# A change to a kernel

A Trainium2 kernel in raw Bass. Each change is traced through the code before it is run; then its result is given, and at the end why.

## The inputs

The reference program's inputs, by name, type and shape:

~~~text
x: float32 [2, 512, 128]
ctx_1024: float32 [2, 32, 128]
mask_BxS2_bf1: bool [2, 32]
g_xattn: float32 [1]
g_ffn: float32 [1]
L0_xattn_ln_x_g: float32 [128]
L0_xattn_ln_x_b: float32 [128]
L0_xattn_ln_l_g: float32 [128]
L0_xattn_ln_l_b: float32 [128]
L0_xattn_qn_g: float32 [64]
L0_xattn_kn_g: float32 [64]
L0_xattn_Wq: float32 [128, 1024]
L0_xattn_Wkv: float32 [128, 2048]
L0_xattn_Wout: float32 [1024, 128]
L0_xattn_bout: float32 [128]
L0_ffn_kernel_router_DE: float32 [128, 8]
L0_ffn_kernel_gating_EDF: float32 [8, 128, 256]
L0_ffn_kernel_up_EDF: float32 [8, 128, 256]
L0_ffn_kernel_down_EFD: float32 [8, 256, 128]
~~~

## The kernel

This version passes the check below. Parts that the changes do not touch are left out, as marked.

~~~python
from contextlib import ExitStack
import concourse.bass as bass
from concourse import mybir
P = 128
F32 = mybir.dt.float32
F32R = mybir.dt.float32r
F16 = mybir.dt.float16
BF16 = mybir.dt.bfloat16
U8 = mybir.dt.uint8
ALU = mybir.AluOpType
ACT = mybir.ActivationFunctionType
AX_X = mybir.AxisListType.X
LN_EPS = 1e-5
RMS_EPS = 1e-8
V_SCALE = 32.0
MASKED = 1e30
def flamingo_gated_block(nc, x, ctx_in, mask, g_xattn, g_ffn, ln_x_g, ln_x_b, ln_l_g, ln_l_b, qn_g, kn_g,
                         Wq, Wkv, Wout, bout, router, w_gate, w_up, w_down, out):
    B, N, D = x.shape
    C = ctx_in.shape[1]
    DH = qn_g.shape[0]
    INNER = Wq.shape[1]
    H = INNER // DH
    HG = 4
    NG = H // HG
    GC = HG * DH
    QT = N // P
    T = B * QT
    KEYS = N + C
    UNIT = QT * HG
    UNITS = B * NG
    ITEMS = UNITS * UNIT
    PER = B * UNIT
    KSTEPS = HG + 1
    TILES = QT + 1
    E, _, F = w_gate.shape
    FC = F // P
    W3 = 3 * GC
    with ExitStack() as ctx:
        def sb(name, shape, dt):
            return ctx.enter_context(nc.sbuf_tensor(name, shape, dt))
        def ps(name, shape, dt):
            return ctx.enter_context(nc.psum_tensor(name, shape, dt))
        def sem(name):
            return ctx.enter_context(nc.semaphore(name))
        scores = [ps(f"scores{k}", [P, 1024], F32) for k in range(2)]
        turned = ps("turned", [P, 512], F32)
        attn_o = ps("attn_o", [P, 512], F32)
        proj_qk = ps("proj_qk", [P, 512], F32)
        proj_v = ps("proj_v", [P, 512], F32)
        x_sb = sb("x_sb", [P, T, D], F32)
        ctx_sb = sb("ctx_sb", [B * C, D], F32)
        gains = sb("gains", [P, 4], F32)
        head_gains = sb("head_gains", [P, 2, DH], F32)
# ... lines 55 to 58 left out
        mask_u8 = sb("mask_u8", [1, B * C], U8)
# ... lines 60 to 83 left out
        LNW = B * N + (B - 1) * C + P
        lnT_hi = sb("lnT_hi", [P, LNW], F32R)
        lnT_lo = sb("lnT_lo", [P, LNW], F32R)
        squares = [sb(f"squares{k}", [P, 512], F32) for k in range(2)]
# ... lines 88 to 101 left out
        NM, SUMS, RAW, SPLIT = 4, 4, 4, 4
# ... lines 103 to 128 left out
        x_in, ctx_inn, gains_in = sem("x_in"), sem("ctx_inn"), sem("gains_in")
# ... lines 130 to 133 left out
        head_gain_ok = sem("head_gain_ok")
        whi_ok, wlo_ok = sem("whi_ok"), sem("wlo_ok")
        bn_ok, var_ok, lnl_ok, lne_ok, newton = sem("bn_ok"), sem("var_ok"), sem("lnl_ok"), sem("lne_ok"), sem("newton")
        z_ok, zT_ok, lnT_ok, lnhi_ok, lnlo_ok = sem("z_ok"), sem("zT_ok"), sem("lnT_ok"), sem("lnhi_ok"), sem("lnlo_ok")
        qk_mm, sq_ok, ss_ok, ms_ok, rl_ok, re_ok = (sem(n) for n in
                                                   ("qk_mm", "sq_ok", "ss_ok", "ms_ok", "rl_ok", "re_ok"))
        rms_step, norm_ok, gain_ok, qkhi_ok, qklo_ok = (sem(n) for n in
                                                        ("rms_step", "norm_ok", "gain_ok", "qkhi_ok", "qklo_ok"))
        qkT_ok, qkst_ok, v_mm, vhi_ok, vlo_ok = (sem(n) for n in ("qkT_ok", "qkst_ok", "v_mm", "vhi_ok", "vlo_ok"))
# ... lines 143 to 156 left out
        def need(eng, s, i, per, c):
            if isinstance(i, int):
                if per * i + c > 0:
                    eng.wait_ge(s, per * i + c)
            else:
                eng.wait_ge(s, i * per + max(c, 1))
        FIRST = 9
        QK_SLOT = [-7, -4, -1, 2, 5]
        V_SLOT = [2, 5, 8, 11, 14]
        T_SLOT = [s + 7 for s in QK_SLOT]
        def is_item(i, n):
            return not isinstance(i, int) or 0 <= PER * i + n < ITEMS
        def units_at(i, n):
            for u, s in ((n // UNIT + 1, n % UNIT), (n // UNIT + 2, n % UNIT - UNIT)):
                if s >= QK_SLOT[0] and (not isinstance(i, int) or 0 <= B * i + u < UNITS):
                    yield u, s
        def tiles_at(i, n, slots, lag):
            for u, s in units_at(i, n):
                for t, at in enumerate(slots):
                    if at + lag == s:
                        yield u, t, TILES * u + t
        def run_slots(eng, slot):
            for n in range(QK_SLOT[0] - UNIT, FIRST):
                slot(0, n)
            with eng.Fori(0, NG - 1) as i:
                for n in range(FIRST, FIRST + PER):
                    slot(i, n)
            for n in range(FIRST, PER + 8):
                slot(NG - 1, n)
        def rows_cols(t):
            return (C, GC) if t == 0 else (P, 0)
        def steps_of(i, n):
            k = KSTEPS * (n // HG) + n % HG
            if n % HG == 0 and is_item(i, n - 1):
                yield k - 1, True
            if is_item(i, n):
                yield k, False
        KP = KSTEPS * PER // HG
        TP = TILES * B
        GP = PER // HG
        CH_B0A, CH_CTX, CH_B0B, CH_B1A, CH_B1B, CH_2A, CH_2B = range(7)
        CHAIN_ROWS = [P, B * C, P, P, P, P, P]
        CHAIN_COLS = [QT, 1, QT, QT, QT, QT, QT]
        XPER = 2 * B * FC
        XFIRST = 6
        XSLOTS = E * B * FC
        def is_slot(i, n):
            return not isinstance(i, int) or 0 <= XPER * i + n < XSLOTS
        def run_expert_slots(eng, slot):
            for n in range(-2, XFIRST):
                slot(0, n)
            with eng.Fori(0, E // 2 - 1) as i:
                for n in range(XFIRST, XFIRST + XPER):
                    slot(i, n)
            for n in range(XFIRST, XPER + 4):
                slot(E // 2 - 1, n)
        def expert_of(n):
            return n // 4, (n % 4) // FC, n % FC
        block = ctx.enter_context(nc.Block())
        @block.sync
        def _(sp):
            x_v = x.rearrange("b (t p) d -> p (b t) d", p=P)
            sp.dma_start(x_sb[:, 0:QT, :], x_v[:, 0:QT, :]).then_inc(x_in, 16)
            wq_v = Wq.rearrange("d (g c) -> d g c", g=NG)
            wkv_v = Wkv.rearrange("d (k g c) -> d k g c", k=2, g=NG)
            w_v = wqkv[:, :].rearrange("p (g k c) -> p g k c", g=NG, k=3)
            sp.dma_start(w_v[:, 0, 0, :], wq_v[:, 0, :]).then_inc(w0_in, 16)
            sp.dma_start(w_v[:, 0, 1:3, :], wkv_v[:, :, 0, :]).then_inc(w0_in, 16)
            sp.dma_start(x_sb[:, QT:T, :], x_v[:, QT:T, :]).then_inc(x_in2, 16)
            sp.dma_start(w_v[:, 1:NG, 0, :], wq_v[:, 1:NG, :]).then_inc(w_in, 16)
            sp.dma_start(w_v[:, 1:NG, 1, :], wkv_v[:, 0, 1:NG, :]).then_inc(w_in, 16)
            sp.dma_start(w_v[:, 1:NG, 2, :], wkv_v[:, 1, 1:NG, :]).then_inc(w_in, 16)
            sp.dma_start(bout_b[:, :], bout.partition_broadcast(P)).then_inc(rest_in, 16)
            sp.dma_start(wr[:, :], router).then_inc(rest_in, 16)
            sp.dma_start(wout[:, :, :], Wout.rearrange("(c p) d -> p c d", p=P)).then_inc(rest_in, 16)
            sp.dma_start(wg[:, :].rearrange("p (e f) -> p e f", e=E), w_gate.rearrange("e d f -> d e f")).then_inc(moe_in, 16)
            sp.dma_start(wu[:, :].rearrange("p (e f) -> p e f", e=E), w_up.rearrange("e d f -> d e f")).then_inc(moe_in, 16)
            sp.dma_start(wd[:, :].rearrange("p (e c d) -> p e c d", e=E, c=FC),
                         w_down.rearrange("e (c p) d -> p e c d", p=P)).then_inc(moe_in, 16)
            def slot(i, n):
                for u, t, tau in tiles_at(i, n, V_SLOT, 1):
                    if t == 0:
                        if isinstance(i, int):
                            need(sp, vlo_ok, i, TP, tau + 1)
                        else:
                            need(sp, o_ok, i, GP, QT * (u - 1))
                        for h in range(HG):
                            sp.dma_start(
                                v_bd[u % B][C * h:C * (h + 1), :, DH * h:DH * (h + 1)],
                                v_ctx[u % B][:, h, :, :]).then_inc(vbd_ok, 16)
                for u, t, tau in tiles_at(i, n, T_SLOT, 1):
                    if t == TILES - 1:
                        need(sp, qkst_ok, i, TP, tau + 1)
                        sp.dma_start(k_sw[u % B][0:DH, :, :], k_st[u % B][DH:P, :, :]).then_inc(ksw_ok, 16)
                        sp.dma_start(k_sw[u % B][DH:P, :, :], k_st[u % B][0:DH, :, :]).then_inc(ksw_ok, 16)
            sp.wait_ge(const_ok, 1)
            run_slots(sp, slot)
            out_v = out.rearrange("b (t p) d -> p (b t) d", p=P)
            for half in range(B):
                sp.wait_ge(y_ok, (E - 1) * B * QT + (half + 1) * QT)
                sp.dma_start(out_v[:, half * QT:(half + 1) * QT, :], x1[:, half * QT:(half + 1) * QT, :]).then_inc(out_ok, 16)
            sp.wait_ge(out_ok, 16 * B)
        @block.gpsimd
        def _(pool):
            nc.gpsimd.memset(ident[:, :], 0.0).then_inc(const_z, 1)
            nc.gpsimd.memset(ones_row[:, :], 1.0)
            for e in range(E):
                nc.gpsimd.memset(falling[:, e:e + 1], float(E - e))
            pool.wait_ge(const_z, 1)
            nc.gpsimd.affine_select(out=ident[:, :], in_=ident[:, :], compare_op=ALU.not_equal, fill=1.0, base=0,
                                    pattern=[[-1, P]], channel_multiplier=1).then_inc(ident_h_ok, 1)
            for part in (lnT_hi, lnT_lo):
                nc.gpsimd.memset(part[:, B * (N + C):LNW].bitcast(F32), 0.0)
            for k in range(2):
                nc.gpsimd.memset(qk_hl[k][:, :, :, :], 0.0)
            for k in range(B):
                last = nc.gpsimd.memset(v_bd[k][:, :, :], 0.0)
            last.then_inc(const_ok, 1)
            for g in range(NG):
                pool.wait_ge(whi_ok, g + 1)
                cols = slice(g * W3, (g + 1) * W3)
                nc.gpsimd.tensor_tensor(wqkv_lo[:, cols], wqkv[:, cols], wqkv_hi[:, cols].bitcast(F32),
                                        ALU.subtract).then_inc(wlo_ok, 1)
                if g == 0:
                    pool.wait_ge(head_gain_ok, 1)
            def slot(i, n):
                for u, t, tau in tiles_at(i, n, QK_SLOT, 3):
                    if t:
                        need(pool, norm_ok, i, TP, tau + 1)
                        q = qk[tau % 2][:, 0:GC].rearrange("p (h d) -> p h d", d=DH)
                        nc.gpsimd.tensor_tensor(q, q, head_gain[:, :].unsqueeze(1).broadcast_to([P, HG, DH]),
                                                ALU.mult).then_inc(gain_ok, 1)
                for u, t, tau in tiles_at(i, n, QK_SLOT, 5):
                    rows, c0 = rows_cols(t)
                    need(pool, qkhi_ok, i, TP, tau + 1)
                    hl = qk_hl[tau % 2]
                    nc.gpsimd.tensor_tensor(
                        hl[0:rows, c0 // DH:8, 1, :], qk[tau % 2][0:rows, c0:512].rearrange("p (h d) -> p h d", d=DH),
                        hl[0:rows, c0 // DH:8, 0, :], ALU.subtract).then_inc(qklo_ok, 1)
                for k, is_ctx in steps_of(i, n - 3):
                    w = P if is_ctx else 512
                    need(pool, phi_ok, i, KP, k + 1)
                    need(pool, pv_ok, i, KP, k + 1 - SPLIT)
                    nc.gpsimd.tensor_tensor(p_lo[k % SPLIT][:, 0:w], p_raw[k % RAW][:, 0:w], p_hi[k % SPLIT][:, 0:w],
                                            ALU.subtract).then_inc(plo_ok, 1)
            run_slots(pool, slot)
            def expert_slot(i, n):
                e, half, c = expert_of(n + 2)
                if (n + 2) % 4 == 0 and is_slot(i, n + 2):
                    need(pool, wsp_hi, i, 4, 2 * e + 2)
                    need(pool, u_mm, i, XPER, 4 * (e - 1))
                    for k, w in enumerate((wg, wu)):
                        nc.gpsimd.tensor_tensor(wgu_lo[e % 2][:, k * F:(k + 1) * F], w[:, bass.ds(i * (2 * F) + e * F, F)],
                                                wgu_hi[e % 2][:, k * F:(k + 1) * F].bitcast(F32),
                                                ALU.subtract).then_inc(wsp_lo, 1)
            run_expert_slots(pool, expert_slot)
        @block.scalar
        def _(act):
            act.dma_start(gates[:, 0:1], g_xattn.partition_broadcast(P)).then_inc(gates_in, 16)
            act.dma_start(gates[:, 1:2], g_ffn.partition_broadcast(P)).then_inc(gates_in, 16)
            act.dma_start(ctx_sb[:, :], ctx_in.rearrange("b c d -> (b c) d")).then_inc(ctx_inn, 16)
            for k, g in enumerate((ln_l_g, ln_l_b, ln_x_g, ln_x_b)):
                act.dma_start(gains[:, k:k + 1], g.unsqueeze(1)).then_inc(gains_in, 16)
            act.dma_start(head_gains[:, 0, :], qn_g.partition_broadcast(P)).then_inc(gains_in, 16)
            act.dma_start(head_gains[:, 1, :], kn_g.partition_broadcast(P)).then_inc(gains_in, 16)
            act.dma_start(mask_u8[:, :], mask.rearrange("b c -> (b c)").unsqueeze(0)).then_inc(gains_in, 16)
            act.wait_ge(gates_in, 32)
            nc.scalar.activation(gates_t[:, :], gates[:, :], ACT.Tanh).then_inc(gate_ok, 1)
            nc.scalar.preload_act_table_set("natural_log_exp_and_others")
            def rsqrt_start(c):
                r, n = CHAIN_ROWS[c], CHAIN_COLS[c]
                act.wait_ge(var_ok, c + 1)
                nc.scalar.activation(ln_l[0:r, c, 0:n], ln_v[0:r, c, 0:n], ACT.Ln).then_inc(lnl_ok, 1)
                act.wait_ge(lnl_ok, c + 1)
                nc.scalar.activation(ln_e[0:r, c, 0:n], ln_l[0:r, c, 0:n], ACT.Exp, scale=-0.5).then_inc(lne_ok, 1)
            def weights_hi(g):
                act.wait_ge(w0_in if g == 0 else w_in, 32 if g == 0 else 48)
                nc.scalar.copy(wqkv_hi[:, g * W3:(g + 1) * W3], wqkv[:, g * W3:(g + 1) * W3]).then_inc(whi_ok, 1)
            rsqrt_start(CH_B0A)
            rsqrt_start(CH_CTX)
            weights_hi(0)
            rsqrt_start(CH_B0B)
            rsqrt_start(CH_B1A)
            act.wait_ge(gains_in, 16 * 7)
            def with_gain(k, bank, cols, g):
                act.wait_ge(zT_ok, k + 1)
                w = cols.stop - cols.start
                nc.scalar.activation(lnT[:, cols], bank[:, 0:w], ACT.Identity, scale=gains[:, g:g + 1],
                                     bias=gains[:, g + 1:g + 2]).then_inc(lnT_ok, 1)
            with_gain(0, turned, slice(B * N, B * N + B * C), 2)
            with_gain(1, proj_qk, slice(0, N), 0)
            rsqrt_start(CH_B1B)
            weights_hi(1)
            with_gain(2, proj_v, slice(N, B * N), 0)
            weights_hi(2)
            weights_hi(3)
            def raw(i, k, w):
                need(act, pT_ok, i, KP, k + 1)
                need(act, plo_ok, i, KP, k + 1 - RAW)
                nc.scalar.copy(p_raw[k % RAW][:, 0:w], turned[:, 0:w]).then_inc(raw_ok, 1)
            def slot(i, n):
                rms = list(tiles_at(i, n, QK_SLOT, 2))
                m = n - 1
                if is_item(i, m):
                    g = m // HG
                    need(act, max_ok, i, PER, m + 1)
                    need(act, pT_ok, i, KP, KSTEPS * (g - 1))
                    need(act, o_ok, i, GP, g - SUMS + 1)
                    nc.scalar.activation(probs[g % 2][:, m % HG, :], scores[m % 2][:, 0:KEYS], ACT.Exp,
                                         bias=neg_max[:, m % NM:m % NM + 1],
                                         accum_out=sums[:, g % SUMS, m % HG:m % HG + 1]).then_inc(exp_ok, 1)
                for u, t, tau in rms:
                    rows, c0 = rows_cols(t)
                    need(act, ms_ok, i, TP, tau + 1)
                    nc.scalar.activation(rms_l[0:rows, tau % 2, c0 // DH:8], meansq[0:rows, tau % 2, c0 // DH:8],
                                         ACT.Ln).then_inc(rl_ok, 1)
                for u, t, tau in rms:
                    rows, c0 = rows_cols(t)
                    need(act, rl_ok, i, TP, tau + 1)
                    nc.scalar.activation(rms_e[0:rows, tau % 2, c0 // DH:8], rms_l[0:rows, tau % 2, c0 // DH:8],
                                         ACT.Exp, scale=-0.5).then_inc(re_ok, 1)
                steps = list(steps_of(i, n - 2))
                if steps and steps[0][1]:
                    raw(i, steps[0][0], P)
                for u, t, tau in tiles_at(i, n, V_SLOT, 0):
                    rows, _ = rows_cols(t)
                    need(act, v_mm, i, TP, tau + 1)
                    if t == 0:
                        need(act, vbd_ok, i, 16 * HG * B, 16 * HG * (u - 1))
                        o = v_ctx[u % B][:, :, 0, :]
                        p = proj_v[0:C, 0:GC].rearrange("p (h d) -> p h d", d=DH)
                    else:
                        need(act, pv_ok, i, KP, KSTEPS * QT * (u - 1) - 1)
                        o = v_hl[u % B][:, 0, t - 1, :]
                        p = proj_v[:, 0:GC]
                    nc.scalar.activation(o, p, ACT.Copy, scale=V_SCALE).then_inc(vhi_ok, 1)
                for u, t, tau in tiles_at(i, n, QK_SLOT, 1):
                    rows, c0 = rows_cols(t)
                    need(act, qk_mm, i, TP, tau + 1)
                    need(act, ss_ok, i, TP, tau - 1)
                    nc.scalar.activation(squares[tau % 2][0:rows, c0:512], proj_qk[0:rows, c0:512],
                                         ACT.Square).then_inc(sq_ok, 1)
                for u, t, tau in tiles_at(i, n, T_SLOT, 1):
                    need(act, qkT_ok, i, TP, tau + 1)
                    need(act, s_ok, i, PER, UNIT * (u - 1))
                    tr = proj_v[:, :].bitcast(F16)
                    if t == 0:
                        nc.scalar.copy(k_st[u % B][:, :, N:KEYS],
                                       tr[:, 512:1024].rearrange("p (h c) -> p h c", c=P)[:, :, 0:C]).then_inc(qkst_ok, 1)
                    else:
                        cols = slice((t - 1) * P, t * P)
                        nc.scalar.copy(q_st[u % B][:, :, cols], tr[:, 0:512].rearrange("p (h c) -> p h c", c=P))
                        nc.scalar.copy(k_st[u % B][:, :, cols],
                                       tr[:, 512:1024].rearrange("p (h c) -> p h c", c=P)).then_inc(qkst_ok, 1)
                if steps and not steps[-1][1]:
                    raw(i, steps[-1][0], 512)
            run_slots(act, slot)
            for t in range(T):
                act.wait_ge(oT_mm, t + 1)
                if t >= 2:
                    act.wait_ge(y_mm, t - 1)
                nc.scalar.copy(oT[t % 2][:, 0:512], scores[t % 2][:, 0:512]).then_inc(oTa_ok, 1)
            rsqrt_start(CH_2A)
            rsqrt_start(CH_2B)
            for b in range(B):
                act.wait_ge(z2T_ok, b + 1)
                nc.scalar.copy(x2T[:, b * N:(b + 1) * N], (turned, attn_o)[b][:, :]).then_inc(x2T_ok, 1)
                act.wait_ge(x2T_ok, b + 1)
                nc.scalar.copy(x2T_hi[:, b * N:(b + 1) * N], x2T[:, b * N:(b + 1) * N]).then_inc(x2hi_ok, 1)
# ... lines 426 to 430 left out
            def expert_slot(i, n):
                e, half, c = expert_of(n + 2)
                if (n + 2) % 4 == 0 and is_slot(i, n + 2):
                    need(act, u_mm, i, XPER, 4 * (e - 1))
                    for k, w in enumerate((wg, wu)):
                        nc.scalar.copy(wgu_hi[e % 2][:, k * F:(k + 1) * F],
                                       w[:, bass.ds(i * (2 * F) + e * F, F)]).then_inc(wsp_hi, 1)
                if is_slot(i, n):
                    need(act, g_mm, i, XPER, n + 1)
                    need(act, gt_ok, i, XPER, n - 1)
                    nc.scalar.activation(th[n % 2][:, :], scores[n % 2][:, 0:512], ACT.Tanh, scale=0.5).then_inc(th_ok, 1)
            run_expert_slots(act, expert_slot)
        @block.vector
        def _(dve):
            def norm_stats(k, rows, src):
                nc.vector.bn_stats(stats[0:rows, k, :], src).then_inc(bn_ok, 1)
            def norm_moments(k, rows, done):
                dve.wait_ge(bn_ok, done)
                return nc.vector.bn_aggr(moments[0:rows, k, :], stats[0:rows, k, :])
            step = [0]
            def link(ins):
                step[0] += 1
                ins.then_inc(newton, 1)
                dve.wait_ge(newton, step[0])
            def rsqrt_finish(c):
                r, n = CHAIN_ROWS[c], CHAIN_COLS[c]
                v, e = ln_v[0:r, c, 0:n], ln_e[0:r, c, 0:n]
                a = [ln_t[0:r, c, k, 0:n] for k in range(3)]
                dve.wait_ge(lne_ok, c + 1)
                link(nc.vector.tensor_tensor(a[0], e, e, ALU.mult))
                link(nc.vector.tensor_tensor(a[1], a[0], v, ALU.mult))
                link(nc.vector.tensor_scalar(a[2], a[1], -0.5, 1.5, ALU.mult, ALU.add))
                link(nc.vector.tensor_tensor(ln_r[0:r, c, 0:n], a[2], e, ALU.mult))
            def first_norm(b, c):
                tiles = range(b * QT, (b + 1) * QT)
                dve.wait_ge(x_in if b == 0 else x_in2, 16)
                done = bn[0]
                for t in tiles:
                    norm_stats(t, P, x_sb[:, t, :])
                    bn[0] += 1
                for k, t in enumerate(tiles):
                    last = norm_moments(t, P, done + k + 1)
                link(last)
                nc.vector.tensor_scalar(ln_v[:, c, :], moments[:, b * QT:(b + 1) * QT, 1], LN_EPS, None,
                                        ALU.add).then_inc(var_ok, 1)
            def second_norm(b, c1, c2):
                var = moments[:, b * QT:(b + 1) * QT, 1]
                link(nc.vector.tensor_tensor(ln_t[:, c2, 0, :], ln_r[:, c1, :], ln_r[:, c1, :], ALU.mult))
                link(nc.vector.tensor_tensor(ln_t[:, c2, 1, :], ln_t[:, c2, 0, :], var, ALU.mult))
                nc.vector.tensor_scalar(ln_v[:, c2, :], ln_t[:, c2, 1, :], LN_EPS, None, ALU.add).then_inc(var_ok, 1)
            def normalise(b, c1, c2):
                link(nc.vector.tensor_tensor(ln_s[:, b * QT:(b + 1) * QT], ln_r[:, c1, :], ln_r[:, c2, :], ALU.mult))
                for t in range(b * QT, (b + 1) * QT):
                    nc.vector.tensor_scalar(z[:, t, :], x_sb[:, t, :], moments[:, t, 0:1], ln_s[:, t:t + 1],
                                            ALU.subtract, ALU.mult).then_inc(z_ok, 1)
            def split_ln(k, cols):
                dve.wait_ge(lnT_ok, k + 1)
                nc.vector.tensor_copy(lnT_hi[:, cols], lnT[:, cols]).then_inc(lnhi_ok, 1)
                dve.wait_ge(lnhi_ok, k + 1)
                nc.vector.tensor_tensor(lnT_lo[:, cols], lnT[:, cols], lnT_hi[:, cols].bitcast(F32),
                                        ALU.subtract).then_inc(lnlo_ok, 1)
# ... lines 492 to 510 left out
            nc.vector.tensor_copy(ident_h[:, :], ident[:, :]).then_inc(ident_h_ok, 1)
            dve.wait_ge(gains_in, 16 * 7)
            nc.vector.scalar_tensor_tensor(out=head_gain[:, :], in0=head_gains[:, 0, :], scalar=DH ** -0.5,
                                           in1=head_gains[:, 1, :], op0=ALU.mult, op1=ALU.mult).then_inc(head_gain_ok, 1)
            nc.vector.tensor_scalar(mask_row[:, :], mask_u8[:, :], 1.0, MASKED, ALU.subtract, ALU.mult).then_inc(mask_ok, 1)
            dve.wait_ge(const_ok, 1)
            split_ln(0, slice(B * N, B * N + B * C))
            split_ln(1, slice(0, N))
            rsqrt_finish(CH_B1B)
            normalise(1, CH_B1A, CH_B1B)
            split_ln(2, slice(N, B * N))
            def newton_step(i, n, k):
                for u, t, tau in tiles_at(i, n, QK_SLOT, 2):
                    rows, c0 = rows_cols(t)
                    h0 = c0 // DH
                    e = rms_e[0:rows, tau % 2, h0:8]
                    a = [rms_t[0:rows, tau % 2, j, h0:8] for j in range(2)]
                    if k == 0:
                        need(dve, re_ok, i, TP, tau + 1)
                        nc.vector.tensor_tensor(a[0], e, meansq[0:rows, tau % 2, h0:8], ALU.mult).then_inc(rms_step, 1)
                    elif k == 1:
                        need(dve, rms_step, i, 3 * TP, 3 * tau + 1)
                        nc.vector.scalar_tensor_tensor(out=a[1], in0=a[0], scalar=-0.5, in1=e, op0=ALU.mult,
                                                       op1=ALU.mult).then_inc(rms_step, 1)
                    else:
                        need(dve, rms_step, i, 3 * TP, 3 * tau + 2)
                        nc.vector.scalar_tensor_tensor(out=rms_r[0:rows, tau % 2, h0:8], in0=a[1], scalar=1.5, in1=e,
                                                       op0=ALU.add, op1=ALU.mult).then_inc(rms_step, 1)
            def slot(i, n):
                if n % HG == 1 and is_item(i, n - 9):
                    g = (n - 9) // HG
                    need(dve, pv_ok, i, KP, KSTEPS * (g + 1))
                    need(dve, den_ok, i, 2 * GP, 2 * g + 2)
                    if g % QT == QT - 1 and (not isinstance(i, int) or B * i + g // QT + 2 < UNITS):
                        need(dve, vlo_ok, i, TP, TILES * (g // QT + 2) + 1)
                    u, qt = g // QT, g % QT
                    t = (u % B) * QT + qt
                    o = o_sb[:, bass.ds(i * GC + (t * INNER + (u // B) * GC), GC)].rearrange("p (h d) -> p h d", d=DH)
                    nc.vector.tensor_tensor(o, attn_o[:, 0:GC].rearrange("p (h d) -> p h d", d=DH),
                                            inv_sums[:, g % 2, :].unsqueeze(2).broadcast_to([P, HG, DH]),
                                            ALU.mult).then_inc(o_ok, 1)
                if is_item(i, n):
# ... lines 553 to 574 left out
                for u, t, tau in tiles_at(i, n, V_SLOT, 0):
# ... lines 576 to 579 left out
                    else:
                        hi, lo = v_hl[u % B][:, 0, t - 1, :], v_hl[u % B][:, 1, t - 1, :]
                        p = proj_v[:, 0:GC]
                    nc.vector.scalar_tensor_tensor(out=lo, in0=p, scalar=V_SCALE, in1=hi, op0=ALU.mult,
                                                   op1=ALU.subtract).then_inc(vlo_ok, 1)
                newton_step(i, n, 2)
                if n % HG == 2 and is_item(i, n - 3):
                    g = (n - 3) // HG
                    need(dve, den_ok, i, 2 * GP, 2 * g + 1)
                    need(dve, o_ok, i, GP, g - 1)
                    nc.vector.reciprocal(inv_sums[:, g % 2, :], sums_s[:, g % 2, :]).then_inc(den_ok, 1)
                for u, t, tau in tiles_at(i, n, QK_SLOT, 2):
                    rows, c0 = rows_cols(t)
                    need(dve, rms_step, i, 3 * TP, 3 * tau + 3)
                    need(dve, qklo_ok, i, TP, tau - 1)
                    nc.vector.tensor_tensor(qk[tau % 2][0:rows, c0:512].rearrange("p (h d) -> p h d", d=DH),
                                            proj_qk[0:rows, c0:512].rearrange("p (h d) -> p h d", d=DH),
                                            rms_r[0:rows, tau % 2, c0 // DH:8].unsqueeze(2).broadcast_to(
                                                [rows, 8 - c0 // DH, DH]), ALU.mult).then_inc(norm_ok, 1)
                for u, t, tau in tiles_at(i, n, QK_SLOT, 3):
                    rows, c0 = rows_cols(t)
                    if t:
                        need(dve, gain_ok, i, B * QT, QT * u + t)
                    else:
                        need(dve, norm_ok, i, TP, tau + 1)
                    need(dve, qkT_ok, i, TP, tau - 1)
                    nc.vector.tensor_copy(qk_hl[tau % 2][0:rows, c0 // DH:8, 0, :],
                                          qk[tau % 2][0:rows, c0:512].rearrange("p (h d) -> p h d", d=DH)).then_inc(qkhi_ok, 1)
                for u, t, tau in tiles_at(i, n, QK_SLOT, 1):
                    rows, c0 = rows_cols(t)
                    h0 = c0 // DH
                    need(dve, sq_ok, i, TP, tau + 1)
                    need(dve, norm_ok, i, TP, tau - 1)
# ... lines 613 to 619 left out
            def oT_half(t):
                dve.wait_ge(oT_mm, t + 1)
                if t >= 2:
                    dve.wait_ge(y_mm, t - 1)
                nc.vector.tensor_copy(oT[t % 2][:, 512:1024], scores[t % 2][:, 512:1024]).then_inc(oTv_ok, 1)
            dve.wait_ge(rest_in, 16 * 3)
            nc.vector.tensor_copy(wr_hl[:, 0, :], wr[:, :]).then_inc(wr_ok, 1)
# ... lines 627 to 657 left out
            def over(v):
                return v.unsqueeze(2).broadcast_to([P, T, E])
            fall = falling[:, :].unsqueeze(1).broadcast_to([P, T, E])
            rstep = [0]
            def rlink(ins):
                rstep[0] += 1
                ins.then_inc(rt_step, 1)
                dve.wait_ge(rt_step, rstep[0])
# ... lines 666 to 702 left out
            def expert_slot(i, n):
# ... lines 704 to 715 left out
                if is_slot(i, m) and m % FC == FC - 1:
                    e, half, _ = expert_of(m)
                    need(dve, d_mm, i, XPER, m + 1)
                    for k in range(QT):
                        t = half * QT + k
                        need(dve, y_ok, i, 2 * T, T * (e - 1) + t + 1)
                        nc.vector.scalar_tensor_tensor(
                            out=x1[:, t, :], in0=(turned, attn_o)[half][:, k * D:(k + 1) * D],
                            scalar=w_tok[:, t, bass.ds(i * 2 + e, 1)], in1=x1[:, t, :], op0=ALU.mult,
                            op1=ALU.add).then_inc(y_ok, 1)
            run_expert_slots(dve, expert_slot)
        @block.tensor
        def _(pe):
            pe.wait_ge(ident_h_ok, 1)
            pe.wait_ge(z_ok, 1)
            nc.tensor.transpose(turned[:, 0:B * C], z[0:B * C, T, :], ident[0:B * C, 0:B * C]).then_inc(zT_ok, 1)
            for b, bank in enumerate((proj_qk, proj_v)):
                for t in range(QT):
                    pe.wait_ge(z_ok, 1 + b * QT + t + 1)
                    last = nc.tensor.transpose(bank[:, t * P:(t + 1) * P], z[:, b * QT + t, :], ident[:, :])
                last.then_inc(zT_ok, 1)
            pe.wait_ge(ident_h_ok, 2)
            pe.wait_ge(mask_ok, 1)
            def project(i, u, t, out_ap, c0, cols):
                first = B * N + (u % B) * C if t == 0 else (u % B) * N + (t - 1) * P
                toks = slice(first, first + P)
                w = bass.ds(i * W3 + ((u // B) * W3 + c0), cols)
                nc.tensor.matmul(out_ap, lnT_hi[:, toks], wqkv_hi[:, w], start=True, stop=False)
                nc.tensor.matmul(out_ap, lnT_hi[:, toks], wqkv_lo[:, w], start=False, stop=False)
                return nc.tensor.matmul(out_ap, lnT_lo[:, toks], wqkv_hi[:, w], start=False, stop=True)
            def proj_v_free(i, u, s):
                jobs = sorted([(a, 0, t) for t, a in enumerate(V_SLOT)] + [(a, 1, t) for t, a in enumerate(T_SLOT)])
                k = jobs.index(s)
                v, (_, kind, t) = (u, jobs[k - 1]) if k else (u - 1, jobs[-1])
                need(pe, (vlo_ok, qkst_ok)[kind], i, TP, TILES * v + t + 1)
            def times_values(i, k, cols, o, vh, vl, wait, start, stop):
                hi, lo = p_hi[k % SPLIT], p_lo[k % SPLIT]
                if wait:
                    need(pe, phi_ok, i, KP, k + 1)
                nc.tensor.matmul(o, hi[:, cols], vh, start=start, stop=False, skip_group_check=True)
                nc.tensor.matmul(o, hi[:, cols], vl, start=False, stop=False, skip_group_check=True)
                if wait:
                    need(pe, plo_ok, i, KP, k + 1)
                return nc.tensor.matmul(o, lo[:, cols], vh, start=False, stop=stop, skip_group_check=True)
            def slot(i, n):
                if (n - 5) % HG == 0 and is_item(i, n - 6):
                    u = (n - 6) // UNIT
                    if (n - 6) % UNIT == HG - 1:
                        need(pe, vbd_ok, i, 16 * HG * B, 16 * HG * (u + 1))
                    times_values(i, KSTEPS * ((n - 5) // HG) - 1, slice(0, P), attn_o[:, 0:GC], v_bd[u % B][:, 0, :],
                                 v_bd[u % B][:, 1, :], True, False, True).then_inc(pv_ok, 1)
                if is_item(i, n):
                    u, qt, h = n // UNIT, (n % UNIT) // HG, n % HG
                    b = u % B
                    if n % UNIT == 0:
                        need(pe, qkst_ok, i, TP, TILES * (u + 1))
                        need(pe, ksw_ok, i, 32 * B, 32 * (u + 1))
                    need(pe, exp_ok, i, PER, n - 1)
                    q = q_st[b][:, h, qt * P:(qt + 1) * P]
                    s = scores[n % 2]
                    nc.tensor.matmul(s[:, 0:N], q, k_st[b][:, h, 0:N], start=True, stop=False)
                    nc.tensor.matmul(s[:, N:KEYS], q, k_st[b][:, h, N:KEYS], start=True, stop=False)
                    nc.tensor.matmul(s[:, 0:N], q, k_sw[b][:, h, 0:N], start=False, stop=True)
                    nc.tensor.matmul(s[:, N:KEYS], q, k_sw[b][:, h, N:KEYS], start=False, stop=False)
                    nc.tensor.matmul(s[:, N:KEYS], ones_row[:, :], mask_row[:, b * C:(b + 1) * C], start=False,
                                     stop=True).then_inc(s_ok, 1)
                for u, t, tau in tiles_at(i, n, V_SLOT, 0):
                    proj_v_free(i, u, (V_SLOT[t], 0, t))
                    project(i, u, t, proj_v[:, 0:GC], 2 * GC, GC).then_inc(v_mm, 1)
                if (n - 2) % HG == 0 and is_item(i, n - 3):
                    g = (n - 3) // HG
                    need(pe, pack_ok, i, GP, g + 1)
                    need(pe, raw_ok, i, KP, KSTEPS * g + HG)
                    nc.tensor.transpose(turned[:, 0:P], probs_c[g % 2][:, :], ident[:, :]).then_inc(pT_ok, 1)
                if is_item(i, n - 2):
                    m = n - 2
# ... lines 792 to 794 left out
                    for c in range(QT):
                        last = nc.tensor.transpose(turned[:, c * P:(c + 1) * P],
                                                   probs[(m // HG) % 2][:, m % HG, c * P:(c + 1) * P], ident[:, :])
                    last.then_inc(pT_ok, 1)
                for u, t, tau in tiles_at(i, n, QK_SLOT, 0):
                    need(pe, wlo_ok, i, 1, u // B + 1)
                    if isinstance(i, int) and i == 0 and u < B:
                        pe.wait_ge(lnlo_ok, (2 if u == 0 else 3) if t else 1)
                    need(pe, norm_ok, i, TP, tau)
                    _, c0 = rows_cols(t)
                    project(i, u, t, proj_qk[:, c0:512], c0, 2 * GC - c0).then_inc(qk_mm, 1)
                for u, t, tau in tiles_at(i, n, T_SLOT, 0):
                    proj_v_free(i, u, (T_SLOT[t], 1, t))
                    need(pe, qklo_ok, i, TP, tau + 1)
                    _, c0 = rows_cols(t)
                    tr = proj_v[:, :].bitcast(F16)
                    for j in range(c0 // DH, 8):
                        last = nc.tensor.transpose(tr[:, j * P:(j + 1) * P], qk_hl[tau % 2][:, j, :, :], ident_h[:, :])
                    last.then_inc(qkT_ok, 1)
                if is_item(i, n - 5):
                    m = n - 5
                    u, h = m // UNIT, m % HG
                    if m % UNIT == 0:
                        need(pe, vlo_ok, i, TP, TILES * (u + 1))
                    if h == 0:
                        need(pe, o_ok, i, GP, m // HG)
                    k = KSTEPS * (m // HG) + h
                    for c in range(QT):
                        vh, vl = (v_hl[u % B][:, part, c, h * DH:(h + 1) * DH] for part in range(2))
                        last = times_values(i, k, slice(c * P, (c + 1) * P), attn_o[:, h * DH:(h + 1) * DH], vh, vl,
                                            c == 0, h == 0 and c == 0, False)
                    last.then_inc(pv_ok, 1)
            run_slots(pe, slot)
            def turn(t):
                if t < 2:
                    pe.wait_ge(o_ok, NG * T)
                else:
                    pe.wait_ge(oTa_ok, t - 1)
                    pe.wait_ge(oTv_ok, t - 1)
                for c in range(H // 2):
                    last = nc.tensor.transpose(scores[t % 2][:, c * P:(c + 1) * P],
                                               o_sb[:, t * INNER + c * P:t * INNER + (c + 1) * P], ident[:, :])
                last.then_inc(oT_mm, 1)
# ... lines 838 to 897 left out
_INS = ['x', 'ctx_1024', 'mask_BxS2_bf1', 'g_xattn', 'g_ffn', 'L0_xattn_ln_x_g', 'L0_xattn_ln_x_b', 'L0_xattn_ln_l_g',
# ... lines 899 to 901 left out
_OUTS = [((2, 512, 128), 'float32')]
def kernel(**inputs):
# ... lines 904 to 909 left out
    for name in _INS:
        a = _np.ascontiguousarray(inputs[name])
        arrays[f"in_{name}_dram"] = a
        args.append(nc.dram_tensor(f"in_{name}_dram", a.shape, _mybir.dt.from_np(a.dtype), kind="ExternalInput").ap())
    for k, (shape, dtype) in enumerate(_OUTS):
        dt = _mybir.dt.from_np(_np.dtype(dtype))
        args.append(nc.dram_tensor(f"out_{k}_dram", shape, dt, kind="ExternalOutput").ap())
# ... lines 917 to 921 left out
~~~

## The check

Each version is built for the chip and then run in the instruction-level simulator with its race detector on. The run must end, and the outputs must be finite and agree with the reference within bounds. A version can fail by a data race, a semaphore race, a deadlock, NaN or inf, wrong values, a read of memory that it has not written, or a refusal by the build. The simulator fills memory that was never written with NaN and refuses most reads of bytes that still belong to an earlier tile.

## Change 1, to the kernel above

~~~diff
--- before.py
+++ after.py
@@ -164,6 +164,18 @@
         QK_SLOT = [-7, -4, -1, 2, 5]
         V_SLOT = [2, 5, 8, 11, 14]
         T_SLOT = [s + 7 for s in QK_SLOT]
+        FIRST_QK = [s - UNIT + 4 for s in range(TILES)]
+        first_shift = {id(QK_SLOT): FIRST_QK, id(T_SLOT): [s + 5 for s in FIRST_QK],
+                       id(V_SLOT): [s + 7 for s in FIRST_QK]}
+        WEIGHTS = [-6, -5, -4]
+        BATCH1 = -7
+        def is_first(i, u):
+            return isinstance(i, int) and B * i + u == 0
+        def qk_bank(i, u, t):
+            return (scores[1][:, 512:1024], scores[0][:, 0:512], scores[0][:, 512:1024], scores[1][:, 0:512],
+                    proj_qk[:, :])[t] if is_first(i, u) else proj_qk[:, :]
+        def turn_bank(i, u, t):
+            return ((attn_o, turned)[t % 2] if is_first(i, u) else proj_v)[:, :].bitcast(F16)
         def is_item(i, n):
             return not isinstance(i, int) or 0 <= PER * i + n < ITEMS
         def units_at(i, n):
@@ -173,10 +185,12 @@
         def tiles_at(i, n, slots, lag):
             for u, s in units_at(i, n):
                 for t, at in enumerate(slots):
+                    if is_first(i, u):
+                        at = first_shift[id(slots)][t] + UNIT
                     if at + lag == s:
                         yield u, t, TILES * u + t
         def run_slots(eng, slot):
-            for n in range(QK_SLOT[0] - UNIT, FIRST):
+            for n in range(FIRST_QK[0], FIRST):
                 slot(0, n)
             with eng.Fori(0, NG - 1) as i:
                 for n in range(FIRST, FIRST + PER):
@@ -220,9 +234,14 @@
             wq_v = Wq.rearrange("d (g c) -> d g c", g=NG)
             wkv_v = Wkv.rearrange("d (k g c) -> d k g c", k=2, g=NG)
             w_v = wqkv[:, :].rearrange("p (g k c) -> p g k c", g=NG, k=3)
+            for k, g in enumerate((ln_l_g, ln_l_b, ln_x_g, ln_x_b)):
+                sp.dma_start(gains[:, k:k + 1], g.unsqueeze(1)).then_inc(gains_in, 16)
             sp.dma_start(w_v[:, 0, 0, :], wq_v[:, 0, :]).then_inc(w0_in, 16)
             sp.dma_start(w_v[:, 0, 1:3, :], wkv_v[:, :, 0, :]).then_inc(w0_in, 16)
             sp.dma_start(x_sb[:, QT:T, :], x_v[:, QT:T, :]).then_inc(x_in2, 16)
+            sp.dma_start(head_gains[:, 0, :], qn_g.partition_broadcast(P)).then_inc(gains_in, 16)
+            sp.dma_start(head_gains[:, 1, :], kn_g.partition_broadcast(P)).then_inc(gains_in, 16)
+            sp.dma_start(mask_u8[:, :], mask.rearrange("b c -> (b c)").unsqueeze(0)).then_inc(gains_in, 16)
             sp.dma_start(w_v[:, 1:NG, 0, :], wq_v[:, 1:NG, :]).then_inc(w_in, 16)
             sp.dma_start(w_v[:, 1:NG, 1, :], wkv_v[:, 0, 1:NG, :]).then_inc(w_in, 16)
             sp.dma_start(w_v[:, 1:NG, 2, :], wkv_v[:, 1, 1:NG, :]).then_inc(w_in, 16)
@@ -272,21 +291,24 @@
             for k in range(B):
                 last = nc.gpsimd.memset(v_bd[k][:, :, :], 0.0)
             last.then_inc(const_ok, 1)
-            for g in range(NG):
+            def weights_lo(g):
                 pool.wait_ge(whi_ok, g + 1)
                 cols = slice(g * W3, (g + 1) * W3)
                 nc.gpsimd.tensor_tensor(wqkv_lo[:, cols], wqkv[:, cols], wqkv_hi[:, cols].bitcast(F32),
                                         ALU.subtract).then_inc(wlo_ok, 1)
-                if g == 0:
-                    pool.wait_ge(head_gain_ok, 1)
+            weights_lo(0)
+            pool.wait_ge(head_gain_ok, 1)
             def slot(i, n):
+                if isinstance(i, int) and i == 0 and n - 5 in WEIGHTS:
+                    weights_lo(1 + WEIGHTS.index(n - 5))
                 for u, t, tau in tiles_at(i, n, QK_SLOT, 3):
                     if t:
                         need(pool, norm_ok, i, TP, tau + 1)
                         q = qk[tau % 2][:, 0:GC].rearrange("p (h d) -> p h d", d=DH)
                         nc.gpsimd.tensor_tensor(q, q, head_gain[:, :].unsqueeze(1).broadcast_to([P, HG, DH]),
                                                 ALU.mult).then_inc(gain_ok, 1)
-                for u, t, tau in tiles_at(i, n, QK_SLOT, 5):
+                for u, t, tau in [x for lag in (4, 5) for x in tiles_at(i, n, QK_SLOT, lag)
+                                  if is_first(i, x[0]) == (lag == 4)]:
                     rows, c0 = rows_cols(t)
                     need(pool, qkhi_ok, i, TP, tau + 1)
                     hl = qk_hl[tau % 2]
@@ -315,11 +337,7 @@
             act.dma_start(gates[:, 0:1], g_xattn.partition_broadcast(P)).then_inc(gates_in, 16)
             act.dma_start(gates[:, 1:2], g_ffn.partition_broadcast(P)).then_inc(gates_in, 16)
             act.dma_start(ctx_sb[:, :], ctx_in.rearrange("b c d -> (b c) d")).then_inc(ctx_inn, 16)
-            for k, g in enumerate((ln_l_g, ln_l_b, ln_x_g, ln_x_b)):
-                act.dma_start(gains[:, k:k + 1], g.unsqueeze(1)).then_inc(gains_in, 16)
-            act.dma_start(head_gains[:, 0, :], qn_g.partition_broadcast(P)).then_inc(gains_in, 16)
-            act.dma_start(head_gains[:, 1, :], kn_g.partition_broadcast(P)).then_inc(gains_in, 16)
-            act.dma_start(mask_u8[:, :], mask.rearrange("b c -> (b c)").unsqueeze(0)).then_inc(gains_in, 16)
+            nc.scalar.preload_act_table_set("exp_and_others")
             act.wait_ge(gates_in, 32)
             nc.scalar.activation(gates_t[:, :], gates[:, :], ACT.Tanh).then_inc(gate_ok, 1)
             nc.scalar.preload_act_table_set("natural_log_exp_and_others")
@@ -346,15 +364,16 @@
             with_gain(0, turned, slice(B * N, B * N + B * C), 2)
             with_gain(1, proj_qk, slice(0, N), 0)
             rsqrt_start(CH_B1B)
-            weights_hi(1)
-            with_gain(2, proj_v, slice(N, B * N), 0)
-            weights_hi(2)
-            weights_hi(3)
             def raw(i, k, w):
                 need(act, pT_ok, i, KP, k + 1)
                 need(act, plo_ok, i, KP, k + 1 - RAW)
                 nc.scalar.copy(p_raw[k % RAW][:, 0:w], turned[:, 0:w]).then_inc(raw_ok, 1)
             def slot(i, n):
+                if isinstance(i, int) and i == 0:
+                    if n == BATCH1:
+                        with_gain(2, turned, slice(N, B * N), 0)
+                    if n in WEIGHTS:
+                        weights_hi(1 + WEIGHTS.index(n))
                 rms = list(tiles_at(i, n, QK_SLOT, 2))
                 m = n - 1
                 if is_item(i, m):
@@ -394,12 +413,12 @@
                     rows, c0 = rows_cols(t)
                     need(act, qk_mm, i, TP, tau + 1)
                     need(act, ss_ok, i, TP, tau - 1)
-                    nc.scalar.activation(squares[tau % 2][0:rows, c0:512], proj_qk[0:rows, c0:512],
+                    nc.scalar.activation(squares[tau % 2][0:rows, c0:512], qk_bank(i, u, t)[0:rows, c0:512],
                                          ACT.Square).then_inc(sq_ok, 1)
                 for u, t, tau in tiles_at(i, n, T_SLOT, 1):
                     need(act, qkT_ok, i, TP, tau + 1)
                     need(act, s_ok, i, PER, UNIT * (u - 1))
-                    tr = proj_v[:, :].bitcast(F16)
+                    tr = turn_bank(i, u, t)
                     if t == 0:
                         nc.scalar.copy(k_st[u % B][:, :, N:KEYS],
                                        tr[:, 512:1024].rearrange("p (h c) -> p h c", c=P)[:, :, 0:C]).then_inc(qkst_ok, 1)
@@ -518,7 +537,6 @@
             split_ln(1, slice(0, N))
             rsqrt_finish(CH_B1B)
             normalise(1, CH_B1A, CH_B1B)
-            split_ln(2, slice(N, B * N))
             def newton_step(i, n, k):
                 for u, t, tau in tiles_at(i, n, QK_SLOT, 2):
                     rows, c0 = rows_cols(t)
@@ -537,6 +555,8 @@
                         nc.vector.scalar_tensor_tensor(out=rms_r[0:rows, tau % 2, h0:8], in0=a[1], scalar=1.5, in1=e,
                                                        op0=ALU.add, op1=ALU.mult).then_inc(rms_step, 1)
             def slot(i, n):
+                if isinstance(i, int) and n == BATCH1:
+                    split_ln(2, slice(N, B * N))
                 if n % HG == 1 and is_item(i, n - 9):
                     g = (n - 9) // HG
                     need(dve, pv_ok, i, KP, KSTEPS * (g + 1))
@@ -593,7 +613,7 @@
                     need(dve, rms_step, i, 3 * TP, 3 * tau + 3)
                     need(dve, qklo_ok, i, TP, tau - 1)
                     nc.vector.tensor_tensor(qk[tau % 2][0:rows, c0:512].rearrange("p (h d) -> p h d", d=DH),
-                                            proj_qk[0:rows, c0:512].rearrange("p (h d) -> p h d", d=DH),
+                                            qk_bank(i, u, t)[0:rows, c0:512].rearrange("p (h d) -> p h d", d=DH),
                                             rms_r[0:rows, tau % 2, c0 // DH:8].unsqueeze(2).broadcast_to(
                                                 [rows, 8 - c0 // DH, DH]), ALU.mult).then_inc(norm_ok, 1)
                 for u, t, tau in tiles_at(i, n, QK_SLOT, 3):
@@ -729,11 +749,12 @@
             pe.wait_ge(ident_h_ok, 1)
             pe.wait_ge(z_ok, 1)
             nc.tensor.transpose(turned[:, 0:B * C], z[0:B * C, T, :], ident[0:B * C, 0:B * C]).then_inc(zT_ok, 1)
-            for b, bank in enumerate((proj_qk, proj_v)):
+            def turn_rows(b, bank):
                 for t in range(QT):
                     pe.wait_ge(z_ok, 1 + b * QT + t + 1)
                     last = nc.tensor.transpose(bank[:, t * P:(t + 1) * P], z[:, b * QT + t, :], ident[:, :])
                 last.then_inc(zT_ok, 1)
+            turn_rows(0, proj_qk)
             pe.wait_ge(ident_h_ok, 2)
             pe.wait_ge(mask_ok, 1)
             def project(i, u, t, out_ap, c0, cols):
@@ -758,6 +779,9 @@
                     need(pe, plo_ok, i, KP, k + 1)
                 return nc.tensor.matmul(o, lo[:, cols], vh, start=False, stop=stop, skip_group_check=True)
             def slot(i, n):
+                if isinstance(i, int) and n == BATCH1:
+                    pe.wait_ge(lnT_ok, 1)
+                    turn_rows(1, turned)
                 if (n - 5) % HG == 0 and is_item(i, n - 6):
                     u = (n - 6) // UNIT
                     if (n - 6) % UNIT == HG - 1:
@@ -780,7 +804,10 @@
                     nc.tensor.matmul(s[:, N:KEYS], ones_row[:, :], mask_row[:, b * C:(b + 1) * C], start=False,
                                      stop=True).then_inc(s_ok, 1)
                 for u, t, tau in tiles_at(i, n, V_SLOT, 0):
-                    proj_v_free(i, u, (V_SLOT[t], 0, t))
+                    if not is_first(i, u):
+                        proj_v_free(i, u, (V_SLOT[t], 0, t))
+                    elif t:
+                        need(pe, vlo_ok, i, TP, tau)
                     project(i, u, t, proj_v[:, 0:GC], 2 * GC, GC).then_inc(v_mm, 1)
                 if (n - 2) % HG == 0 and is_item(i, n - 3):
                     g = (n - 3) // HG
@@ -800,14 +827,22 @@
                     need(pe, wlo_ok, i, 1, u // B + 1)
                     if isinstance(i, int) and i == 0 and u < B:
                         pe.wait_ge(lnlo_ok, (2 if u == 0 else 3) if t else 1)
-                    need(pe, norm_ok, i, TP, tau)
+                        if u == 0 and t == TILES - 1:
+                            pe.wait_ge(lnT_ok, 2)
+                    if not is_first(i, u):
+                        need(pe, norm_ok, i, TP, tau)
                     _, c0 = rows_cols(t)
-                    project(i, u, t, proj_qk[:, c0:512], c0, 2 * GC - c0).then_inc(qk_mm, 1)
+                    project(i, u, t, qk_bank(i, u, t)[:, c0:512], c0, 2 * GC - c0).then_inc(qk_mm, 1)
                 for u, t, tau in tiles_at(i, n, T_SLOT, 0):
-                    proj_v_free(i, u, (T_SLOT[t], 1, t))
+                    if not is_first(i, u):
+                        proj_v_free(i, u, (T_SLOT[t], 1, t))
+                    elif t == 1:
+                        pe.wait_ge(lnT_ok, 3)
+                    elif t > 1:
+                        need(pe, qkst_ok, i, TP, tau - 1)
                     need(pe, qklo_ok, i, TP, tau + 1)
                     _, c0 = rows_cols(t)
-                    tr = proj_v[:, :].bitcast(F16)
+                    tr = turn_bank(i, u, t)
                     for j in range(c0 // DH, 8):
                         last = nc.tensor.transpose(tr[:, j * P:(j + 1) * P], qk_hl[tau % 2][:, j, :, :], ident_h[:, :])
                     last.then_inc(qkT_ok, 1)
~~~

### Trace

1. The diff in order.
 - Setup: FIRST_QK, first_shift, WEIGHTS, BATCH1, qk_bank (scores halves, proj_qk) and turn_bank (attn_o, turned).
 - tiles_at takes shifted slots for unit 0; run_slots starts at FIRST_QK[0].
 - sync takes the seven gains_in loads from scalar.
 - gpsimd: weights_lo(0) up front, 1 to 3 inside slots; the low split at lag 4 for unit 0.
 - scalar: an extra table preload; weights_hi(1..3) and with_gain(2), now from `turned`, inside slots; Square and copies read the new banks.
 - vector: split_ln(2) inside slot BATCH1; norm reads qk_bank.
 - tensor: turn_rows(1, turned) inside slot BATCH1; changed waits on V, QK and T tiles.

2. Sizes. `q`/`k` columns end at 512 = 2*GC, so GC = 256, DH = 64. N = 512, B = 2, QT = 4, HG = 4, UNIT = 16, TILES = 5, TP = 10. WEIGHTS has three entries beside weights 0, consistent with NG = 4. FIRST_QK = [-12,-11,-10,-9,-8]; unit 0 T slots = [-7,-6,-5,-4,-3]; unit 0 V slots = [-5,-4,-3,-2,-1].

3. Does tiles_at find every unit 0 tile? For n in -16..-1, units_at gives u = 0 with s = n+16, and `at` becomes FIRST_QK[t]+16. Tile 0 at lag 0 matches n = -12, tile 4 at lag 3 matches -5, T tile 4 at lag 1 matches -2, V tile 4 matches -1. All fall below n = 0, so none is lost. The loop and the tail have is_first false: i is not an int there, or i = NG-1 with u above 0.

4. Moved loads. gains_in still gets seven increments of 16, and its readers wait for `16 * 7`. The full count means all seven landed, whatever order they finish in. Nothing on sync ahead of them waits. That closes.

5. Banks for unit 0 QK tiles: tile 0 scores[1] upper, tile 1 scores[0] lower, tile 2 scores[0] upper, tile 3 scores[1] lower. Each half is 512 fp32 = 2 KiB, one bank, and the four differ. No earlier write to scores is printed. Tile 4 uses proj_qk, previously holding z of batch 0; `pe.wait_ge(lnT_ok, 2)` waits until with_gain(1) has read it. That closes it.

6. Bank `turned` at BATCH1 = -7: with_gain(0) reads it, and `pe.wait_ge(lnT_ok, 1)` precedes turn_rows(1, turned). Unit 0 T tile 1 writes turned after lnT_ok 3, which follows with_gain(2). T tiles 2..4 wait qkst_ok tau-1, so the copy out of the same bank two tiles back is done. Closed.

7. Buffers of parity tau%2 with tiles one slot apart. norm(tau), slot s+2, waits `qklo_ok ... tau - 1`: lo(tau-2), gpsimd slot s_(tau-2)+4 = s_tau+2. Gpsimd first does gain(tau-1), whose norm was issued in DVE slot s_tau+1, then lo(tau-2), whose hi was issued in the same DVE slot. No cycle there, and qk[tau%2] is not overwritten early.

8. Next buffer, qk_hl. hi(tau), DVE slot s_tau+3, does `need(dve, qkT_ok, i, TP, tau - 1)`. For tau = 0 and 1 the count is at most 0, so there is no wait. For tau = 2 the slot is -10+3 = -7, the wait is qkT_ok >= 1. That increment is T tile 0, PE slot -7.

9. What stands ahead of T tile 0 on PE in slot -7? Tensor matmuls and waits sit in one queue in program order. The slot holds, in order: BATCH1 (lnT_ok 1, z_ok, transposes), then V (none until -5), then the QK loop, then the T loop. QK loop at n = -7: -7//16 = -1 and -7%16 = 9, so units_at yields (0, 9) and (1, -7); `s >= QK_SLOT[0]` admits the latter. For unit 1, is_first is false, so `at` = QK_SLOT[0] = -7 matches: tile 0 of unit 1, tau = 5.

10. Its waits: wlo_ok 1, lnlo_ok 1 (t = 0), then, as `not is_first(i, u)`, `need(pe, norm_ok, i, TP, tau)`: norm_ok >= 5. Norms of tau 0..4 are needed. Where is norm(4)? QK lag 2 of tile 4: -8+2 = -6 on DVE.

11. Could DVE reach slot -6 without T tile 0? DVE slot -7 runs split_ln(2) (lnT_ok 3, reachable since ACT's slot -7 opens with with_gain(2) and PE's opens with turn_rows), then norm(3) (slot -9+2 = -7), which brings norm_ok to 4, then hi(2), which waits qkT_ok >= 1. The loop order in the vector slot is norm (lag 2) before hi (lag 3), then lag 1. Slot -6 starts only after hi(2) passes the wait.

12. So PE stands at norm_ok >= 5 holding 4, ahead of T tile 0. DVE stands at qkT_ok >= 1 holding 0, ahead of norm(4). The printed code has `qkT_ok` incremented only by the T loop in PE's slot, and norm_ok only by the norm loop. Neither wait depends on timing.

13. Could an engine get stuck earlier? Slots -12 to -8 on PE: QK tiles 0..4 wait for wlo_ok 1, lnlo_ok 1 or 2, and lnT_ok 2, all produced before the slots. ACT squares tau with ss_ok tau-1, fed by DVE lag 1, two slots earlier. These advance. In the old layout, unit 0 sat at -23..-11 with T tile 0 at -16, so tau = 5 at -7 came well after it.

14. weights_lo(1..3) at gpsimd slots -1, 0, 1 follow weights_hi at -6, -5, -4; wlo_ok 2 is needed only from unit 2 on. The extra preload of `exp_and_others` sits before Tanh, a function the Trainium skill's ScalarE page puts in that set; natural_log_exp is loaded after it. The omitted DVE lines of slot, the item part and the sums among them, cannot move hi(2) after norm(4), printed in another slot.

15. Weighing. No race is seen before slot -7, and every operand keeps its kind and memory. The cross wait of steps 9 to 12 is met on every schedule: PE waits for norm(4), and DVE waits for T(0). The forecast is that the run stops in slot -7 with PE and DVE waiting on each other.

Verdict before the run: it deadlocks (chance of passing: 3 in 100).

### Result

The version deadlocked.

~~~text
DeadlockException: Deadlock detected!
simulate(): machine quiescent with 34 timeline(s) still parked — deadlock:
  core 0 I-165: parked on SemWait { wait: SyncWait { sync_type: semaphore, id: 135, ant_name: Some("qkhi_ok"), wait_mode: sem_ge_imm, wait_value: Some(3), wait_reg: None }, receive_overhead_ns: 35 }
  core 0 I-1961: parked on SemWait { wait: SyncWait { sync_type: semaphore, id: 137, ant_name: Some("qkT_ok"), wait_mode: sem_ge_imm, wait_value: Some(1), wait_reg: None }, receive_overhead_ns: 7 }
[cut]
~~~

## Trying a fix

Steps 8 to 12 found this cycle. In the cut message, `qkT_ok` with `wait_value: Some(1)` is the vector wait before hi(2), and `qkhi_ok` with `Some(3)` is gpsimd's lo(2) behind it. Tensor must issue T tile 0 before tau 5's projection; its `norm_ok` wait must stay, protecting `proj_qk`.

~~~diff
--- before.py
+++ after.py
@@ -824,14 +824,4 @@
                                                    probs[(m // HG) % 2][:, m % HG, c * P:(c + 1) * P], ident[:, :])
                     last.then_inc(pT_ok, 1)
-                for u, t, tau in tiles_at(i, n, QK_SLOT, 0):
-                    need(pe, wlo_ok, i, 1, u // B + 1)
-                    if isinstance(i, int) and i == 0 and u < B:
-                        pe.wait_ge(lnlo_ok, (2 if u == 0 else 3) if t else 1)
-                        if u == 0 and t == TILES - 1:
-                            pe.wait_ge(lnT_ok, 2)
-                    if not is_first(i, u):
-                        need(pe, norm_ok, i, TP, tau)
-                    _, c0 = rows_cols(t)
-                    project(i, u, t, qk_bank(i, u, t)[:, c0:512], c0, 2 * GC - c0).then_inc(qk_mm, 1)
                 for u, t, tau in tiles_at(i, n, T_SLOT, 0):
                     if not is_first(i, u):
@@ -847,4 +837,14 @@
                         last = nc.tensor.transpose(tr[:, j * P:(j + 1) * P], qk_hl[tau % 2][:, j, :, :], ident_h[:, :])
                     last.then_inc(qkT_ok, 1)
+                for u, t, tau in tiles_at(i, n, QK_SLOT, 0):
+                    need(pe, wlo_ok, i, 1, u // B + 1)
+                    if isinstance(i, int) and i == 0 and u < B:
+                        pe.wait_ge(lnlo_ok, (2 if u == 0 else 3) if t else 1)
+                        if u == 0 and t == TILES - 1:
+                            pe.wait_ge(lnT_ok, 2)
+                    if not is_first(i, u):
+                        need(pe, norm_ok, i, TP, tau)
+                    _, c0 = rows_cols(t)
+                    project(i, u, t, qk_bank(i, u, t)[:, c0:512], c0, 2 * GC - c0).then_inc(qk_mm, 1)
                 if is_item(i, n - 5):
                     m = n - 5
~~~

T tile 0 needs only `qklo_ok` 1, produced in gpsimd slot -8. It releases hi(2), then norm(4), then tau 5's projection. T tile 1 follows in slot -6, and hi(3) comes after norm(4), so the cycle does not recur. Every bank wait stays. The swap also changes order at steady-state slots 9 and 12, where T needs only older work. The main risk is a hidden race over reused banks or left-out lines. Chance of passing: 85 in 100.

The patched version passed the check.

The run confirms that the cycle is gone and that no second fault stops this version in the simulator; the patched version was not run on a chip. The patch cures the fault, with every wait and the shifted schedule kept. It changes more of the order than the fault needs: in slot -4 and in loop slots 9, 12, 25 and 28, too, the projection now stands behind the T tile's waits. Hoisting only unit 0's T tiles is another place to mend, not tried.

## Why change 1 failed

The rule comes from the code: each engine meets its waits in program order, so two queues stop for good when each holds, behind its wait, the increment that the other needs. Before the change, unit 0's T tile 0 stood in slot -16, nine slots ahead of tau 5's projection in -7, so the order of the two loops inside one tensor slot did not matter. The shift put both into one slot. A chip would hang too (not run), because the waits sit in the program itself.

The trace in hindsight. The forecast was right. Steps 9 to 12 decided it, and they hold on a recount. Step 14 leaned on left-out vector lines for the sums, but the printed norm and hi loops are enough. The failing run shows that the machine stops, with the vector and gpsimd waits of the cycle's neighbourhood among the parked ones; tensor's wait for `norm_ok` is not in the printed part of the message and follows from the code. The patched version, which keeps the moved loads and the banks of steps 4 to 6 unchanged, supports those steps for the simulator.

To carry over. When a change shifts one unit's slots against another's in a software pipeline, list for each shared slot number which unit's wait comes first on each in-order queue, and check that its producer is not behind, directly or through other queues, a wait for something later on the queue that waits, in that slot or in a later one.
